# A change to a kernel

A Trainium2 kernel in raw Bass. Each change is traced through the code before it is run; then its result is given, and at the end why.

## The inputs

The reference program's inputs, by name, type and shape:

~~~text
x: float32 [4, 1024, 256]
ctx_1024: float32 [4, 77, 256]
mask_BxSxS2_bk1: bool [4, 1024, 77]
L0_attn_Wq: float32 [256, 256]
L0_attn_bq: float32 [256]
L0_attn_Wk: float32 [256, 256]
L0_attn_bk: float32 [256]
L0_attn_Wv: float32 [256, 256]
L0_attn_bv: float32 [256]
L0_attn_Wo: float32 [256, 256]
L0_attn_bo: float32 [256]
L0_attn_W_cross: float32 [16, 16, 16]
L0_attn_shift_weights: float32 [16, 8]
L0_attn_gate: float32 [16]
L0_xattn_Wq: float32 [256, 256]
L0_xattn_Wk: float32 [256, 256]
L0_xattn_Wv: float32 [256, 256]
L0_xattn_Wo: float32 [256, 256]
L0_ffn_w_gate: int32 [768, 256]
L0_ffn_w_up: int32 [768, 256]
L0_ffn_w_down: int32 [256, 768]
~~~

## The kernel

This version passes the check below. Parts that the changes do not touch are left out, as marked.

~~~python
from contextlib import ExitStack
import concourse.bass as bass
from concourse import mybir
F32 = mybir.dt.float32
F32R = mybir.dt.float32r
BF16 = mybir.dt.bfloat16
I32 = mybir.dt.int32
U8 = mybir.dt.uint8
ALU = mybir.AluOpType
ACT = mybir.ActivationFunctionType
AX = mybir.AxisListType.X
P = 128
NEG = -1.0e30
EPS = 1e-5
HG = 4
# ... lines 16 to 18 left out
def need(eng, semaphore, count):
    if count > 0:
        eng.wait_ge(semaphore, count)
def program(nc, x, ctx_t, mask_t, Wq, bq, Wk_t, bk, Wv_t, bv, Wo_t, bo, W_cross, shift_w, gate,
            xWq, xWk, xWv, xWo, gate_t, up_t, down_t, out):
    B, S, D = x.shape
# ... lines 25 to 28 left out
    KT = D // P
# ... lines 30 to 35 left out
    SK = 80
# ... lines 37 to 45 left out
    NCH = B * S // CH
# ... lines 47 to 59 left out
    with root:
# ... lines 61 to 67 left out
        bank = [root.enter_context(nc.psum_tensor(f"bank{i}", [P, 512], F32)) for i in range(8)]
# ... lines 69 to 90 left out
        def moments(v, s_sum, c, src, stat, mom, ve, sign=1.0):
            for j in range(J):
                nc.vector.bn_stats(stat[:, j], src[:, j]).then_inc(s_sum, 1)
# ... lines 94 to 104 left out
        def cut_products(dst, terms):
            n = 0
            for a, b in terms:
                for i, j in ((0, 0), (0, 1), (1, 0)):
                    mm = nc.tensor.matmul(dst, a[:, i], b[:, j], start=(n == 0), stop=(n == 3 * len(terms) - 1))
# ... lines 110 to 174 left out
        s_tr = sem("a_tr")
        s_xh = sem("a_xh")
        s_xt = sem("a_xt")
# ... lines 178 to 187 left out
        TB, QKB, VB = (0, 1), (2, 3, 4, 5), (6, 7)
# ... lines 189 to 193 left out
        def qkv_sync(sp):
            sp.dma_start(xres[:, 0], xv[0]).then_inc(ldx[0], 16)
            for t in range(KT):
                hs = slice(t * HP, (t + 1) * HP)
                with nc.allow_non_contiguous_dma(reason="gates on partitions, a few words"):
                    sp.dma_start(gt[:, t:t + 1],
                                 gate[hs].rearrange("(h a b) -> h a b", a=1, b=1).to_broadcast([HP, HD, 1])).then_inc(s_gate, 16)
            for t in range(KT):
                hs = slice(t * HP, (t + 1) * HP)
                sp.dma_start(sw[:, t, :], shift_w[hs, None, :].to_broadcast([HP, HD, MS])).then_inc(s_small, 16)
            sp.dma_start(wc[:], W_cross.rearrange("(t h) f g -> (h f) t g", t=KT)).then_inc(s_small, 16)
            with nc.allow_non_contiguous_dma(reason="biases on partitions, a few hundred words"):
                sp.dma_start(bq_c[:], bq.rearrange("(t p) -> p t", p=P)).then_inc(s_small, 16)
            sp.dma_start(ctx[:], ctx_t.rearrange("(t p) b s -> p t (b s)", p=P)).then_inc(s_ctx, 16)
            sp.dma_start(xwk[:], xWk.rearrange("(t p) n -> p t n", p=P)).then_inc(s_ctx, 16)
            sp.dma_start(xwv[:], xWv.rearrange("(t p) n -> p t n", p=P)).then_inc(s_ctx, 16)
            with nc.allow_non_contiguous_dma(reason="biases on partitions, a few hundred words"):
                sp.dma_start(qkb[:, 0, :], bk.rearrange("(t p) -> p t", p=P)).then_inc(s_wk, 16)
            sp.dma_start(bv_b[:], bv.rearrange("(a n) -> a n", a=1).to_broadcast([P, D])).then_inc(s_wv, 16)
            for c in range(2, NCH):
                sp.dma_start(xres[:, c], xv[c]).then_inc(ldx[c], 16)
            for dst, src in ((wo, Wo_t), (xwq, xWq), (xwo, xWo)):
                sp.dma_start(dst[:], src.rearrange("(t p) n -> p t n", p=P)).then_inc(s_later, 16)
            sp.dma_start(bo_b[:], bo.rearrange("(a n) -> a n", a=1).to_broadcast([P, D])).then_inc(s_later, 16)
            def chunk(c):
                b, u = c // 2, c % 2
                for n in range(4):
                    sp.wait_ge(s_lo, 4 * c + n + 1)
                    sp.dma_start(qk3[1 - n // KT, b, n % KT, :, :, u * CH:(u + 1) * CH].rearrange("c p s -> p c s"),
                                 parts[:, u, n]).then_inc(so[u], 16)
                sp.wait_ge(s_ve, 2 * c + 2)
                sp.dma_start(vs[b * GB:(b + 1) * GB, :, u * J:(u + 1) * J].rearrange("g p j c -> p g (j c)"),
                             vst[:, u].rearrange("p g j d h -> p g (j d h)")).then_inc(vo[u], 16)
                if c == 1:
                    for o in range(KT):
# ... lines 229 to 235 stand in the diff
                    load_self(sp, 0)
            for c in range(NCH):
                chunk(c)
            load_self(sp, 1)
            for u in range(2):
                sp.wait_ge(so[u], 64 * B)
# ... lines 242 to 247 stand in the diff
            nc.gpsimd.memset(ident[:], 0.0).then_inc(s_g, 1)
            nc.gpsimd.memset(mhalf[:], -0.5).then_inc(s_g, 1)
            nc.gpsimd.memset(ones[:], 1.0).then_inc(s_pad, 1)
            nc.gpsimd.memset(minus[:], -1.0).then_inc(s_pad, 1)
            g.wait_ge(s_g, 4)
            nc.gpsimd.affine_select(out=blk[:], in_=blk[:], compare_op=ALU.is_ge, fill=0.0,
                                    base=0, pattern=[[-HD, HP], [0, HD]], channel_multiplier=1).then_inc(s_g, 1)
            nc.gpsimd.affine_select(out=tau[:], in_=tau[:], compare_op=ALU.not_equal, fill=1.0,
                                    base=0, pattern=[[-1, MS], [1, P]], channel_multiplier=-1).then_inc(s_g, 1)
            nc.gpsimd.affine_select(out=ident[:], in_=ident[:], compare_op=ALU.not_equal, fill=1.0,
                                    base=0, pattern=[[-1, P]], channel_multiplier=1).then_inc(s_g, 1)
            g.wait_ge(s_g, 7)
            nc.gpsimd.affine_select(out=blk[:], in_=blk[:], compare_op=ALU.is_ge, fill=0.0,
                                    base=HD - 1, pattern=[[HD, HP], [0, HD]], channel_multiplier=-1).then_inc(s_g, 1)
            g.wait_ge(s_g, 8)
            def weight_low(raw, w, which):
                g.wait_ge(s_wh, which + 1)
                nc.gpsimd.tensor_tensor(w[:, 1], raw[:], w[:, 0].bitcast(F32), ALU.subtract).then_inc(s_kl, 1)
            nc.gpsimd.memset(kp[:], 0.0).then_inc(s_con, 1)
            power1(g, 0)
            nc.gpsimd.memset(vx[:], 0.0).then_inc(s_con, 1)
            g.wait_ge(s_con, 2)
            nc.gpsimd.memset(vx[0:S2, :, :, HD:VC], 1.0).then_inc(s_con, 1)
            weight_low(n_k, wk, 0)
            weight_low(n_v, wv, 1)
            nc.gpsimd.memset(trif[:], 0.0).then_inc(s_con, 1)
            nc.gpsimd.memset(self_[:], 0.0).then_inc(s_con, 1)
            g.wait_ge(s_con, 5)
            nc.gpsimd.affine_select(out=trif[:, 0, :], in_=trif[:, 0, :], compare_op=ALU.is_ge, fill=NEG,
                                    base=0, pattern=[[-1, P]], channel_multiplier=1).then_inc(s_con, 1)
            nc.gpsimd.affine_select(out=trif[:, 1, :], in_=trif[:, 1, :], compare_op=ALU.is_ge, fill=NEG,
                                    base=0, pattern=[[1, P]], channel_multiplier=-1).then_inc(s_con, 1)
            for part in range(3):
                nc.gpsimd.affine_select(out=self_[:], in_=self_[:], compare_op=ALU.not_equal, fill=1.0,
                                        base=-H * part, pattern=[[-HP, KT], [-1, HP], [0, HD]],
# ... lines 283 to 311 left out
        def qkv_vector(v):
# ... lines 313 to 316 left out
            def turned_low(c):
                for k in range(KT):
                    v.wait_ge(s_xh, KT * c + k + 1)
                    nc.vector.tensor_tensor(xnt[:, c % 2, 1, k], bank[TB[k]][:], xnt[:, c % 2, 0, k].bitcast(F32),
                                            ALU.subtract).then_inc(s_xt, 1)
# ... lines 322 to 348 left out
            for t in range(KT):
                v.wait_ge(s_v, n - KT + 1)
                nc.vector.tensor_scalar(mix[:, t, :], mix[:, t, :], gs[:, 1, t:t + 1], None, ALU.mult).then_inc(s_v, 1)
                n += 1
            for t in range(KT):
                v.wait_ge(s_v, n - KT + 1)
                nc.vector.scalar_tensor_tensor(
                    mix[:, t, :].rearrange("p (h g) -> p h g", h=HP),
                    wc[:, t:t + 1, :].to_broadcast([P, HP, HD]), gs[:, 0, t:t + 1],
                    mix[:, t, :].rearrange("p (h g) -> p h g", h=HP), ALU.mult, ALU.add).then_inc(s_v, 1)
                n += 1
            for t in range(KT):
                v.wait_ge(s_v, n - KT + 1 + t)
                nc.vector.tensor_tensor(ablk[:, t, :].rearrange("p (g h) -> p h g", h=HP),
                                        mix[:, t, :].rearrange("p (h g) -> p h g", h=HP),
                                        blk[:].rearrange("p (h g) -> p h g", h=HP), ALU.mult).then_inc(s_ab, 1)
            turned_low(0)
            stats1(1)
            for o in range(KT):
                ps = bank[CTXK[o]][:, 0:B * S2].rearrange("p (b s) -> p b s", b=B)
                v.wait_ge(s_kh, o + 1)
                nc.vector.tensor_tensor(kr[:, o], ps, kp[:, o, 2, :, 0:S2], ALU.subtract).then_inc(s_kp, 1)
                v.wait_ge(s_kp, 3 * o + 1)
                nc.vector.tensor_copy(kp[:, o, 1, :, 0:S2], kr[:, o]).then_inc(s_kp, 1)
                v.wait_ge(s_kp, 3 * o + 2)
                nc.vector.tensor_tensor(kp[:, o, 0, :, 0:S2], kr[:, o], kp[:, o, 1, :, 0:S2], ALU.subtract).then_inc(s_kp, 1)
            for k in range(KT):
                v.wait_ge(s_wqh, k + 1)
                nc.vector.tensor_tensor(wq[:, 1, k], bank[FOLD[k]][:, 0:D], wq[:, 0, k].bitcast(F32),
                                        ALU.subtract).then_inc(s_wl, 1)
            for c in range(NCH):
                split(c, 0)
                split(c, 1)
                if c + 1 < NCH:
                    turned_low(c + 1)
# ... lines 384 to 392 stand in the diff
                            vst[:, c % 2, :, 2 * w + i, 0:HD].rearrange("p g d h -> p g h d"),
                            bank[VB[w]][:, i * D:(i + 1) * D].rearrange("p (g h d) -> p g h d", g=GB, h=HG),
                            bv_b[:].rearrange("p (g h d) -> p g h d", g=GB, h=HG), ALU.add)
                    m.then_inc(s_ve, 1)
        def qkv_scalar(a):
            def view(w):
                return w.rearrange("(t p) n -> p t n", p=P)
            a.dma_start(n_k[:], view(Wk_t)).then_inc(s_wk, 16)
            a.dma_start(n_v[:], view(Wv_t)).then_inc(s_wv, 16)
            a.dma_start(n_q[:], view(Wq)).then_inc(s_wq, 16)
            a.dma_start(xres[:, 1], xv[1]).then_inc(ldx[1], 16)
            a.wait_ge(s_gate, 16 * KT)
            nc.scalar.activation(ge[:], gt[:], ACT.Exp, scale=-1.0).then_inc(s_a, 1)
            def normalise1(c):
                u = c % 2
                a.wait_ge(s_nm, c + 1)
                need(a, s_tr, KT * (c - 1))
                for j in range(J):
                    nc.scalar.activation(xn[:, u, j], xres[:, c, j], ACT.Identity, scale=rstd[:, u, j:j + 1],
                                         bias=negm[:, u, j:j + 1]).then_inc(s_xn, 1)
            normalise1(0)
            a.wait_ge(s_wk, 32)
            nc.scalar.activation(wk[:, 0], n_k[:], ACT.Identity).then_inc(s_wh, 1)
            a.wait_ge(s_wv, 32)
            nc.scalar.activation(wv[:, 0], n_v[:], ACT.Identity).then_inc(s_wh, 1)
            def turned(c):
                need(a, s_vm, 2 * (c - 1))
                for k in range(KT):
                    a.wait_ge(s_tr, KT * c + k + 1)
                    nc.scalar.activation(xnt[:, c % 2, 0, k], bank[TB[k]][:], ACT.Identity).then_inc(s_xh, 1)
            turned(0)
            a.wait_ge(s_con, 3)
            for o in range(KT):
                a.wait_ge(s_cx, o + 1)
                nc.scalar.activation(kp[:, o, 2, :, 0:S2],
                                     bank[CTXK[o]][:, 0:B * S2].rearrange("p (b s) -> p b s", b=B),
                                     ACT.Identity).then_inc(s_kh, 1)
            for i in range(2):
                a.wait_ge(s_cx, KT + i + 1)
                nc.scalar.activation(vx[0:S2, 2 * i:2 * i + 2, :, 0:HD],
                                     bank[CTXV[i]][0:S2, :].rearrange("p (b h d) -> p b h d", b=2, h=H),
                                     ACT.Identity).then_inc(s_vx, 1)
            a.wait_ge(s_fold, 2)
            nc.scalar.activation(qkb[:, 1, :], FOLDB, ACT.Identity).then_inc(s_a, 1)
            for k in range(KT):
                nc.scalar.activation(wq[:, 0, k], bank[FOLD[k]][:, 0:D], ACT.Identity).then_inc(s_wqh, 1)
            normalise1(1)
            def high(c, n):
                a.wait_ge(s_qk, 4 * c + n + 1)
                nc.scalar.activation(parts[:, c % 2, n, part_at(n, 0)], bank[QKB[n]][:], ACT.Identity,
                                     bias=qkb[:, n // KT, n % KT:n % KT + 1]).then_inc(s_hi, 1)
            def middle(c, n):
                a.wait_ge(s_r, 4 * c + n + 1)
                nc.scalar.activation(parts[:, c % 2, n, part_at(n, 1)], rest[:, n], ACT.Identity).then_inc(s_m, 1)
            a.wait_ge(s_a, 2)
            for c in range(NCH):
                need(a, so[c % 2], 64 * (c // 2))
                high(c, 0)
                high(c, 1)
                middle(c, 0)
                if c + 1 < NCH:
                    turned(c + 1)
                high(c, 2)
                middle(c, 1)
                high(c, 3)
                middle(c, 2)
                middle(c, 3)
                if c + 2 < NCH:
                    normalise1(c + 2)
# ... lines 462 to 467 stand in the diff
                        m = nc.tensor.transpose(bank[TB[k]][:, j * P:(j + 1) * P],
                                                xn[:, c % 2, j, k * P:(k + 1) * P], ident[:])
                    m.then_inc(s_tr, 1)
            def values(c, w):
                need(t, s_ve, 2 * (c - 1) + w + 1)
                if c == 0:
                    t.wait_ge(s_kp, 3 * KT)
                for i in range(2):
                    tok = slice((2 * w + i) * P, (2 * w + i + 1) * P)
                    m = cut_products(bank[VB[w]][:, i * D:(i + 1) * D],
                                     [(xnt[:, c % 2, :, k, tok], wv[:, :, k]) for k in range(KT)])
                m.then_inc(s_vm, 1)
            t.wait_ge(s_g, 8)
            turn(0)
            t.wait_ge(s_ctx, 16 * 3)
            for o in range(KT):
                for k in range(KT):
                    m = nc.tensor.matmul(bank[CTXK[o]][:, 0:B * S2], xwk[:, k, o * P:(o + 1) * P], ctx[:, k],
                                         start=(k == 0), stop=(k == KT - 1))
                m.then_inc(s_cx, 1)
            for i in range(2):
                for bb in range(2):
                    b = 2 * i + bb
                    for k in range(KT):
                        m = nc.tensor.matmul(bank[CTXV[i]][0:S2, bb * D:(bb + 1) * D], ctx[:, k, b * S2:(b + 1) * S2],
                                             xwv[:, k], start=(k == 0), stop=(k == KT - 1))
                m.then_inc(s_cx, 1)
            t.wait_ge(s_ab, KT)
            t.wait_ge(s_wq, 16)
            t.wait_ge(s_small, 16 * N_SMALL)
            for k in range(KT):
                for o in range(KT):
                    m = nc.tensor.matmul(bank[FOLD[k]][:, o * P:(o + 1) * P],
                                         n_q[:, o, k * P:(k + 1) * P], ablk[:, o, :], start=True, stop=True)
            m.then_inc(s_fold, 1)
            for o in range(KT):
                m = nc.tensor.matmul(FOLDB[:, o:o + 1], ablk[:, o, :], bq_c[:, o:o + 1],
                                     start=True, stop=True)
            m.then_inc(s_fold, 1)
            t.wait_ge(s_kl, 2)
            t.wait_ge(s_vx, 2)
            for c in range(NCH):
                t.wait_ge(s_xt, KT * (c + 1))
                for n in range(4):
                    need(t, s_r, 4 * (c - 1) + n + 1)
                    if c == 0 and n == KT:
                        t.wait_ge(s_wl, KT)
                        t.wait_ge(s_a, 2)
                    w_ = (wk, wq)[n // KT]
                    m = cut_products(bank[QKB[n]][:],
                                     [(w_[:, :, k, (n % KT) * P:(n % KT + 1) * P], xnt[:, c % 2, :, k]) for k in range(KT)])
# ... lines 519 to 525 stand in the diff
        def self_plan():
            mx_units, st_units, sets = [], [], []
            for half in range(2):
                for r in range(4):
                    if half:
                        mx_units += [(half, 1, r, h, 1, 0, 512, False) for h in range(HG)]
                    hb = HG // (r + 1)
                    mx_units += [(half, 2 * half, r, h, hb, half * 512, (r + 1) * P, True)
                                 for h in range(0, HG, hb)]
            for half in range(2):
                for kt in range(4 * half + 4):
                    diag = kt >= 4 * half
                    q0 = (kt % 4) * P if diag else 0
                    n = 512 - q0
                    hb = max(1, (512 // n) // 2 * 2)
                    first = len(st_units)
                    st_units += [(half, kt, h, hb, q0, n, diag) for h in range(0, HG, hb)]
                    sets.append((half, kt, first, len(st_units), kt == 0, kt == 4 * half + 3, q0, n, hb))
            return mx_units, st_units, sets
        mx_units, st_units, sets = self_plan()
        NST = len(st_units)
        n_half = sum(1 for m in mx_units if m[0] == 0)
        half_end = [max(s[3] for s in sets if s[0] == h) for h in range(2)]
        joint_end = [sets[s - s % 2 + 1][3] for s in range(len(sets))]
        ring = [("m", i) for i in range(len(mx_units))]
        ring.insert(n_half + 4, ("t", 0))
        ring.append(("t", 1))
        NMX = len(ring)
# ... lines 554 to 559 stand in the diff
            plan += [("p", s, -1) for s in range(len(sets)) if joint_end[s] - 1 == NST + u - LAG]
            plan += [("p", s, 0) for s in range(len(sets)) if joint_end[s] - 1 == u - LAG]
            if u == LATE:
                plan.append(("r", NMX - 1, 0))
            upto = max(0, u - LATE + 1) * (NMX - 1) // (NST - LATE)
            plan += [("r", n, 1) for n in range(at, upto)]
            at = upto
        LEAD = n_half + 5
        def first_plan():
            own = [("r", n, 0) for n in range(LEAD, NMX - 1)]
            order, own = own[:4], own[4:]
            ahead = [("r", n, 1) for n in range(NMX - 1)]
            for u in range(NST):
                order.append(("s", u, 0))
                order += [("p", s, 0) for s in range(len(sets)) if joint_end[s] - 1 == u - LAG]
                if u < half_end[0]:
                    upto = len(own) * (u + 1) // half_end[0] - len(own) * u // half_end[0]
                    at = len(own) * u // half_end[0]
                    order += own[at:at + upto]
                if u == half_end[0] - 1:
                    order += [("r", NMX - 1, 0)] + ahead[:6]
                    ahead = ahead[6:]
                if u >= half_end[0]:
                    w, n = u - half_end[0], NST - half_end[0]
                    order += ahead[len(ahead) * w // n:len(ahead) * (w + 1) // n]
            return order
        side[0] = "right"
        stq, stk, va = [], [], []
        def place_self(scope, n):
            for i in range(len(stq), len(stq) + n):
                stq.append(sb(scope, f"stq{i}", [P, 2, HG, 512], BF16))
                stk.append(sb(scope, f"stk{i}", [P, HG, S], BF16))
                va.append(sb(scope, f"va{i}", [P, NKT, VC, HG]))
        self_right = root.enter_context(ExitStack())
        pm = sb(self_right, "pm", [P, 3, HG, 4])
        mxv = sb(self_right, "mxv", [P, HG * 4])
# ... lines 596 to 603 left out
        s_mxf = sem("b_mxf")
        s_mxe = sem("b_mxe")
# ... lines 606 to 614 left out
        def load_self(eng, g):
# ... lines 616 to 621 left out
            for slot, first, number in Q_RUNS:
                for c in range(2):
                    eng.dma_start(stq[n][HD * slot:HD * (slot + number), c],
                                  qk3[0, b, i // 2, first:first + number, :, c * 512:(c + 1) * 512]
                                  .rearrange("c (r h) s -> (c r) h s", h=HP)[:, heads]).then_inc(ld[n], 16)
            for slot, first, number in K_RUNS:
                eng.dma_start(stk[n][HD * slot:HD * (slot + number)],
                              qk3[1, b, i // 2, first:first + number]
                              .rearrange("c (r h) s -> (c r) h s", h=HP)[:, heads]).then_inc(ld[n], 16)
            eng.dma_start(va[n][:].rearrange("p n d h -> p n (d h)"), vs[g]).then_inc(ld[n], 16)
        def self_sync(sp):
            def maxima(g, c):
                sp.wait_ge(s_mxe, g * NMX + ring.index(("t", c)) + 1)
                sp.dma_start(stq[g % NB][R:RM, c].rearrange("a h q -> a (h q)"),
                             mrow[:, g % 2, c]).then_inc(md[g % 2][c], 16)
            def store(g):
                b, i = g // GB, g % GB
                sp.wait_ge(s_u, 2 * g + 2)
                for h in range(HG):
                    row = HD * (HG * (i % 2) + h)
                    sp.dma_start(oall[row:row + HD, b, i // 2],
                                 u_out[h * VW:h * VW + HD, g % 2]).then_inc(us[g % 2], 16)
                rows = S // DT * HG
                sp.dma_start(den[rows * i:rows * (i + 1), b],
                             u_out[HD:P:VW, g % 2].rearrange("a (c t) -> a c t", t=DT)).then_inc(us[g % 2], 16)
            maxima(0, 0)
            for g in range(G):
                maxima(g, 1)
                if g == 0:
                    for i in range(2, NB):
                        load_self(sp, i)
                if g:
                    store(g - 1)
                    if g + NB - 1 < G:
                        sp.wait_ge(s_pv, g * NST)
                        load_self(sp, g + NB - 1)
                if g + 1 < G:
                    maxima(g + 1, 0)
                b = g // GB - 1
                if b >= 0 and g % GB == 2:
                    store_shares(sp, b)
                if b >= 0 and g % GB == 3:
                    load_shares(sp, b)
            store(G - 1)
        def self_gpsimd(g):
            g.wait_ge(s_later, 16 * 4)
            for c in range(NCH):
                for j in range(J):
                    g.wait_ge(s_mxe, 2 * NMX + 16 * (J * c + j))
# ... lines 671 to 681 stand in the diff
                    return
                half, k, r, h0, hb, _, w, _ = mx_units[m]
                nc.vector.tensor_reduce(pm[:, k, h0:h0 + hb, r],
                                        src[:, 0:hb * w].rearrange("p (h w) -> p h w", h=hb),
                                        AX, ALU.max).then_inc(s_mxe, 1)
                if m == n_half - 1 or m == len(mx_units) - 1:
                    parts_of_max(g, half, N)
            def parts_of_max(g, c, N):
                v.wait_ge(s_mxe, N + 1)
                m = pm[:, c].rearrange("p h r -> p (h r)")
                if c:
                    nc.vector.tensor_tensor(mxv[:], m, pm[:, 2].rearrange("p h r -> p (h r)"), ALU.max).then_inc(s_cmb, 1)
                    v.wait_ge(s_cmb, 3 * g + 2)
                    m = mxv[:]
# ... lines 696 to 703 stand in the diff
                item(g, NMX - 1)
                if g + 1 < G:
                    for n in range(NMX - 1):
                        item(g + 1, n)
                b = g // GB - 1
                if b >= 0 and g % GB == 1:
                    shares(v, b)
            mid_early_vector(v)
        def self_scalar(a):
            def outputs(g, c):
                if c == 0:
                    need(a, us[g % 2], NOUT * (g // 2))
                a.wait_ge(s_pv, g * NST + half_end[c])
                nc.scalar.activation(u_out[:, g % 2, c * 512:(c + 1) * 512], bank[PVB[c]][:],
                                     ACT.Identity).then_inc(s_u, 1)
            for g in range(G):
                for u, (half, kt, h0, hb, q0, n, diag) in enumerate(st_units):
                    U = g * NST + u
                    a.wait_ge(s_st, U + 1)
                    need(a, s_pv, U + 1 - NPS)
                    nc.scalar.activation(prob[:, U % NPS, 0:hb * n], bank[STB[U % NSB]][:, 0:hb * n],
                                         ACT.Exp).then_inc(s_ex, 1)
                    if u == half_end[0] + LAG + 2:
                        outputs(g, 0)
# ... lines 728 to 741 stand in the diff
                                        mt[:, m].rearrange("p t m -> p (t m)"), identb[:]).then_inc(s_mxf, 1)
                    return
                half, k, r, h0, hb, k0, w, diag = mx_units[m]
                for h in range(hb):
                    mm = nc.tensor.matmul(dst[:, h * w:(h + 1) * w],
                                          stq[i][0:R, half, h0 + h, r * P:(r + 1) * P],
                                          stk[i][0:R, h0 + h, k0:k0 + w],
                                          start=(h == 0), stop=not diag, skip_group_check=True)
                if diag:
                    mm = nc.tensor.matmul(dst[:, 0:hb * w].rearrange("p (h w) -> p h w", h=hb)[:, :, w - P:w],
                                          identb[:], tri_q[:, 0:hb], start=False, stop=True, skip_group_check=True)
                mm.then_inc(s_mxf, 1)
            def scores(g, u):
                i, U = g % NB, g * NST + u
                half, kt, h0, hb, q0, n, diag = st_units[u]
                if g < NB and u == 0:
                    t.wait_ge(s_set[g], 16)
                if u == 0 or u == half_end[0]:
                    t.wait_ge(md[g % 2][half], 16 * (g // 2 + 1))
                need(t, s_ex, U + 1 - NSB)
                dst = bank[STB[U % NSB]]
                for h in range(hb):
                    mm = nc.tensor.matmul(dst[:, h * n:(h + 1) * n],
                                          stk[i][0:RM, h0 + h, kt * P:(kt + 1) * P], stq[i][0:RM, half, h0 + h, q0:q0 + n],
                                          start=(h == 0), stop=not diag, skip_group_check=True)
                if diag:
                    mm = nc.tensor.matmul(dst[:, 0:hb * n].rearrange("p (h n) -> p h n", h=hb)[:, :, 0:P],
                                          identb[:], tri_k[:, 0:hb], start=False, stop=True, skip_group_check=True)
                mm.then_inc(s_st, 1)
            def products(g, s):
                half, kt, first, end, fresh, last, q0, n, hb = sets[s]
                if fresh:
                    need(t, s_u, 2 * g + half - 1)
                t.wait_ge(s_ex, g * NST + end)
                for h in range(HG):
                    mm = nc.tensor.matmul(bank[PVB[half]][h * VW:h * VW + VC, q0:512], va[g % NB][:, kt, :, h],
# ... lines 778 to 785 stand in the diff
            t.wait_ge(s_ve, 2 * NCH)
            for g in range(G):
                for what, which, ahead in plan if g else first_plan():
                    if g == G - 1 and what == "s" and which in EARLY:
                        if which == min(EARLY):
                            t.wait_ge(s_mxe, G * NMX)
                        EARLY[which](t)
                    if what == "s":
                        scores(g, which)
                    elif what == "p" and g + ahead >= 0:
                        products(g + ahead, which)
                    elif what == "r" and g + ahead < G:
                        maxima(g + ahead, which)
            for s in range(len(sets)):
                if joint_end[s] - 1 > NST - 1 - LAG:
                    products(G - 1, s)
        s_rd = sem("c_rd")
        s_rs = sem("c_rs")
        s_rl = sem("c_rl")
        s_bc = sem("c_bc")
        s_on = sem("c_on")
        s_pj = sem("c_pj")
        s_x1 = sem("c_x1_")
        cs_sum = sem("c_sum")
        cs_pow = sem("c_pow")
        cs_nm = sem("c_nm")
        cs_xn = sem("c_xn_")
        cs_tr = sem("c_tr")
        cs_xt = sem("c_xt")
        cs_q = sem("c_q")
        cs_hi = sem("c_hi")
        cs_r = sem("c_r")
        cs_m = sem("c_m")
        cs_lo = sem("c_lo")
        cso = sems("c_so", 2)
        OB, QB, BB, EB = (0, 1), (4, 5), (6, 7), 2
# ... lines 822 to 883 left out
        def early(at, fn):
            self_early[at] = fn
# ... lines 886 to 1069 left out
        def load_keys(sp):
            sp.wait_ge(s_u, 2 * G)
            for slot, first, number in K_RUNS:
                for o in range(KT):
                    sp.dma_start(xstk[HD * slot:HD * (slot + number), o * HP:(o + 1) * HP]
                                 .rearrange("p h b s -> p h (b s)"),
                                 xk3[o, first:first + number].rearrange("c (r h) s -> (c r) h s", h=HP)).then_inc(s_kx, 16)
# ... lines 1077 to 1083 left out
        def load_weight(sp, n):
            if n == 2:
                sp.wait_ge(s_fl, NPC)
            src = (gate_t, up_t, down_t)[n]
            sp.dma_start(iw[:, n % 2].rearrange("p (t n) -> p t n", n=src.shape[1]),
                         src.rearrange("(t p) n -> p t n", p=P)).then_inc(s_iw[n], 16)
# ... lines 1090 to 1107 left out
        def load_cross(sp, g):
            b, i = g // GB, g % GB
            for slot, first, number in Q_RUNS:
                for c in range(2):
                    sp.dma_start(xstq[i][HD * slot:HD * (slot + number), c],
                                 xq3[b, i // 2, first:first + number, :, c * 512:(c + 1) * 512]
                                 .rearrange("c (r h) s -> (c r) h s", h=HP)
                                 [:, HG * (i % 2):HG * (i % 2 + 1)]).then_inc(xld[i], 16)
        def cross_sync(sp, first):
# ... lines 1117 to 1120 left out
            if first:
# ... lines 1122 to 1147 left out
        def cross_vector(v, first):
            def item(N):
                kind, g, m = order2[N]
                src = bank[MXB[N % NMB]]
                v.wait_ge(xs_mxf, N + 1)
                if kind == "t":
                    nc.vector.tensor_copy(xmrow[:, g % 2, m], src[0:32, 0:P // 2].bitcast(BF16)).then_inc(xs_mxe, 1)
                elif kind == "s":
                    o = sums_of(g, m)
                    nc.vector.tensor_tensor(o, src[:], o, ALU.mult).then_inc(xs_mxe, 1)
                elif kind == "o":
                    x_ = xres[:, g, 2 * m:2 * m + 2].rearrange("p j d -> p (j d)")
                    nc.vector.tensor_tensor(x_, src[:], x_, ALU.add).then_inc(xs_mxe, 1)
                else:
                    half, r = m // 4, m % 4
                    nc.vector.tensor_reduce(xpm[:, half, :, r], src[:, 0:HG * SK].rearrange("p (h w) -> p h w", h=HG),
                                            AX, ALU.max).then_inc(xs_mxe, 1)
                    if r == 3:
                        v.wait_ge(xs_mxe, N + 1)
# ... lines 1167 to 1170 left out
            if first:
                for N in range(len(lead2)):
                    item(N)
                return
            N = len(lead2)
            for g in range(G):
                b, i = g // GB - 1, g % GB
                for u, due in enumerate(steps2[g]):
                    if b >= 0 and i == 1 and u == 4:
                        shares3(v, b)
                    for _ in due:
                        item(N)
                        N += 1
# ... lines 1184 to 1187 left out
        def cross_scalar(a):
# ... lines 1189 to 1194 left out
            for g in range(G):
                for u in range(NST2):
                    U = g * NST2 + u
# ... lines 1198 to 1207 left out
        def cross_tensor(t, first):
            def item(N):
                kind, g, m = order2[N]
                i, b = g % GB, g // GB
                dst = bank[MXB[N % NMB]]
                if kind == "m" and m == 0:
                    t.wait_ge(xld[i], 32 * len(Q_RUNS) * (b + 1))
                need(t, xs_mxe, N + 1 - NMB)
                if kind == "s":
                    t.wait_ge(s_rl2, 16 * (g // 2 + 1))
                    nc.tensor.matmul(dst[:], sel[:, m], shares_of(g), start=True, stop=True).then_inc(xs_mxf, 1)
                    return
                if kind == "o":
                    t.wait_ge(xs_mxe, place2["s", g, KT - 1] + 1)
                    project3(dst, g, m).then_inc(xs_mxf, 1)
                    return
                if kind == "t":
                    t.wait_ge(xs_mt, 2 * g + m + 1)
                    nc.tensor.transpose(dst[0:32, 0:P // 2].bitcast(BF16),
                                        xmt[:, m].rearrange("p t m -> p (t m)"), identb[:]).then_inc(xs_mxf, 1)
                    return
                for h in range(HG):
                    nc.tensor.matmul(dst[:, h * SK:(h + 1) * SK], xstq[i][0:R, m // 4, h, m % 4 * P:(m % 4 + 1) * P],
                                     xstk[0:R, i * HG + h, b], start=(h == 0), stop=False, skip_group_check=True)
                nc.tensor.matmul(dst[:, 0:HG * SK], mk[:, b, m * P:(m + 1) * P], negid[:].rearrange("k h l -> k (h l)"),
                                 start=False, stop=True, skip_group_check=True).then_inc(xs_mxf, 1)
            def scores(g, u):
# ... lines 1235 to 1239 left out
                dst = bank[STB[U % NSB]]
                q = slice(half * 512, half * 512 + 512)
                at = (i * HG + h) * B * SK + b * SK
                cols = min(P, H * B * SK - at)
                nc.tensor.matmul(dst[0:cols, :], xstk[:].rearrange("p h b s -> p (h b s)")[0:RM, at:at + cols],
                                 xstq[i][0:RM, half, h], start=True, stop=False, skip_group_check=True)
                nc.tensor.matmul(dst[0:cols, :], negid[:].rearrange("k h l -> k (h l)")[:, 0:cols], mk[:, b, q],
# ... lines 1247 to 1255 left out
            if first:
# ... lines 1257 to 1259 left out
                for N in range(len(lead2)):
                    item(N)
                return
            N = len(lead2)
            for g in range(G):
                for what, which, ahead in plan2:
                    if what == "s":
                        scores(g, which)
                    elif what == "p" and g + ahead >= 0:
                        products(g + ahead, which)
                    elif what == "r":
                        for _ in steps2[g][which]:
                            item(N)
                            N += 1
# ... lines 1274 to 1333 left out
        def project3(dst, c, w):
            for i in range(2):
                for k in range(KT):
                    mm = nc.tensor.matmul(dst[:, i * D:(i + 1) * D], sums_of(c, k)[:, (2 * w + i) * P:(2 * w + i + 1) * P],
# ... lines 1338 to 1581 left out
        xu = sb(cross_left, "xu", [P, 2, S])
        xprob = sb(cross_left, "xprob", [SK, NPS2, 512])
        iw = sb(cross_left, "iw", [P, 2, KT * HID], I32)
        xstq.append(sb(cross_left, f"xstq{GB - 1}", [P, 2, HG, 512], BF16))
        cross_left.close()
        cross.close()
        last = root.enter_context(ExitStack())
        yo = sb(last, "e_yo", [P, 2, J, D])
        exnt = sb(last, "e_xnt", [P, 2, 2, KT, CH], F32R)
        sg = sb(last, "e_sg", [P, 2, CH])
        hf = sb(last, "e_hf", [P, 2, CH])
        ht = sb(last, "e_ht", [P, 2, 2, HT, CH], F32R)
        with nc.Block() as block:
            @block.sync
            def _(sp):
                qkv_sync(sp)
                barrier(sp, 1)
                self_sync(sp)
                mid_sync(sp)
                arrive(sp)
                cross_sync(sp, True)
                sp.wait_ge(s_phase, 10)
                cross_sync(sp, False)
                ffn_sync(sp)
                barrier(sp, 3)
            @block.gpsimd
            def _(g):
                qkv_gpsimd(g)
                barrier(g, 1)
                self_gpsimd(g)
                mid_gpsimd(g)
                barrier(g, 2)
                cross_gpsimd(g)
                ffn_gpsimd(g)
                barrier(g, 3)
            @block.vector
# ... lines 1618 to 1626 stand in the diff
                v.wait_ge(s_phase, 10)
                cross_vector(v, False)
                ffn_vector(v)
                barrier(v, 3)
            @block.scalar
            def _(a):
                qkv_scalar(a)
                barrier(a, 1)
                self_scalar(a)
                mid_scalar(a)
                barrier(a, 2)
                cross_scalar(a)
                ffn_scalar(a)
                barrier(a, 3)
            @block.tensor
# ... lines 1642 to 1650 stand in the diff
                t.wait_ge(s_phase, 10)
                cross_tensor(t, False)
                ffn_tensor(t)
                barrier(t, 3)
def kernel(**inputs):
    import numpy as np
    import concourse.bacc as bacc
    from concourse.bass_utils import run_bass_kernel_spmd
    given = {name: np.asarray(a) for name, a in inputs.items()}
    hd = given["L0_attn_W_cross"].shape[1]
    def rows_first(w):
        a = w.reshape(w.shape[:-1] + (-1, P // hd, hd))
        return np.swapaxes(a, -1, -2).reshape(w.shape)
    laid = [
        ("x", given["x"]),
        ("ctx_t", given["ctx_1024"].transpose(2, 0, 1)),
        ("mask_t", given["mask_BxSxS2_bk1"].transpose(2, 0, 1)),
        ("Wq", given["L0_attn_Wq"]),
        ("bq", given["L0_attn_bq"]),
        ("Wk_t", rows_first(given["L0_attn_Wk"].T)),
        ("bk", rows_first(given["L0_attn_bk"])),
        ("Wv_t", given["L0_attn_Wv"].T),
        ("bv", given["L0_attn_bv"]),
        ("Wo_t", given["L0_attn_Wo"].T),
        ("bo", given["L0_attn_bo"]),
        ("W_cross", given["L0_attn_W_cross"]),
        ("shift_w", given["L0_attn_shift_weights"]),
        ("gate", given["L0_attn_gate"]),
        ("xWq", rows_first(given["L0_xattn_Wq"])),
        ("xWk", rows_first(given["L0_xattn_Wk"])),
        ("xWv", given["L0_xattn_Wv"]),
        ("xWo", given["L0_xattn_Wo"]),
        ("gate_t", given["L0_ffn_w_gate"].T),
        ("up_t", given["L0_ffn_w_up"].T),
        ("down_t", given["L0_ffn_w_down"].T),
# ... lines 1686 to 1696 left out
~~~

## The check

Each version is built for the chip and then run in the instruction-level simulator with its race detector on. The run must end, and the outputs must be finite and agree with the reference within bounds. A version can fail by a data race, a semaphore race, a deadlock, NaN or inf, wrong values, a read of memory that it has not written, or a refusal by the build. The simulator fills memory that was never written with NaN and refuses most reads of bytes that still belong to an earlier tile. The race detector takes semaphore waits and drains, with what follows from them, as order. Queue order serves between TensorE's matmuls and transposes, except in the row-tile case below; on another engine it does not order a compute instruction's write after an earlier compute instruction's read, whatever the distance. It also counts as data races, when nothing orders them, two engines on one PSUM bank and 32-partition quadrant, reads included; two matmuls from different row tiles of one tiling mode into one bank and quadrant; and two Pool instructions in which different Q7 cores both read or both write the same 16 partitions, the cores being counted from each operand's start partition. A wait on an engine's compute instruction covers its earlier compute instructions. Most reads of SBUF or PSUM bytes last written under another tensor's name are refused, padding included.

## Change 1, to the kernel above

~~~diff
--- before.py
+++ after.py
@@ -229,7 +229,7 @@
                         sp.wait_ge(s_kp, 3 * KT)
                         sp.dma_start(xk3[o].rearrange("c p s -> p c s"),
                                      kp[:, o].rearrange("p c b s -> p c (b s)")).then_inc(ko, 16)
-                if c == 3:
+                if c == 2:
                     for w in range(2):
                         sp.wait_ge(so[w], 64)
                         sp.wait_ge(vo[w], 16)
@@ -242,6 +242,17 @@
                 sp.wait_ge(vo[u], 16 * B)
             sp.wait_ge(ko, 16 * KT)
             sp.wait_ge(s_later, 16 * 4)
+        AHEAD_AT = {(NCH - 3, 0): 2, (NCH - 3, 1): 2, (NCH - 2, 0): 2, (NCH - 2, 1): 2, (NCH - 1, 0): 2, (NCH - 1, 1): 1}
+        N_AHEAD = sum(AHEAD_AT.values())
+        def ahead(c, w):
+            at = sum(AHEAD_AT[k] for k in AHEAD_AT if k < (c, w))
+            return range(at, at + AHEAD_AT.get((c, w), 0))
+        def tensor_ahead(t, c, w):
+            if ahead(c, w):
+                self_tensor(t, ahead(c, w))
+        def vector_ahead(v, c, w):
+            if ahead(c, w):
+                self_vector(v, ahead(c, w))
         def qkv_gpsimd(g):
             nc.gpsimd.memset(blk[:], 1.0).then_inc(s_g, 1)
             nc.gpsimd.memset(tau[:], 0.0).then_inc(s_g, 1)
@@ -384,9 +395,12 @@
                 if c + 2 < NCH:
                     stats1(c + 2)
                 split(c, 2)
+                vector_ahead(v, c, 0)
                 split(c, 3)
                 need(v, vo[c % 2], 16 * (c // 2))
                 for w in range(2):
+                    if w:
+                        vector_ahead(v, c, 1)
                     v.wait_ge(s_vm, 2 * c + w + 1)
                     for i in range(2):
                         m = nc.vector.tensor_tensor(
@@ -462,6 +476,8 @@
         def qkv_tensor(t):
             def turn(c):
                 t.wait_ge(s_xn, J * (c + 1))
+                if c > NCH - 2:
+                    t.wait_ge(s_mxe, ahead(c - 2, 1).stop)
                 for k in range(KT):
                     need(t, s_xt, KT * (c - 1) + k + 1)
                     for j in range(J):
@@ -519,7 +535,9 @@
                     m.then_inc(s_qk, 1)
                     if n == 1 and c + 1 < NCH:
                         turn(c + 1)
+                tensor_ahead(t, c, 0)
                 values(c, 0)
+                tensor_ahead(t, c, 1)
                 values(c, 1)
             t.wait_ge(s_xt, KT * NCH)
             t.wait_ge(s_r, 4 * (NCH - 1) + 1)
@@ -554,6 +572,8 @@
         NPS, LAG, LATE = 16, 3, 3
         MXB, STB, PVB = (0, 1, 2), (3, 4, 5), (6, 7)
         NMB, NSB = len(MXB), len(STB)
+        def mx_bank(N):
+            return TB[N % 2] if N < N_AHEAD else MXB[N % NMB]
         plan, at = [], 0
         for u in range(NST):
             plan.append(("s", u, 0))
@@ -671,11 +691,11 @@
                     nc.gpsimd.tensor_tensor(xres[:, c, j], xres[:, c, j], bo_b[:], ALU.add).then_inc(s_xb, 1)
             power2(g, 0)
             power2(g, 1)
-        def self_vector(v, first):
+        def self_vector(v, some):
             def item(g, n):
                 kind, m = ring[n]
                 N = g * NMX + n
-                src = bank[MXB[N % NMB]]
+                src = bank[mx_bank(N)]
                 v.wait_ge(s_mxf, N + 1)
                 if kind == "t":
                     nc.vector.tensor_copy(mrow[:, g % 2, m], src[0:32, 0:P // 2].bitcast(BF16)).then_inc(s_mxe, 1)
@@ -696,8 +716,8 @@
                 nc.vector.tensor_copy(mt[:, c, 0], m).then_inc(s_cmb, 1)
                 v.wait_ge(s_cmb, 3 * g + (3 if c else 1))
                 nc.vector.tensor_tensor(mt[:, c, 1], m, mt[:, c, 0], ALU.subtract).then_inc(s_mt, 1)
-            if first:
-                for n in range(NMX - 1):
+            if some:
+                for n in some:
                     item(0, n)
                 return
             for g in range(G):
@@ -728,14 +748,16 @@
                     if g and u == LAG + 2:
                         outputs(g - 1, 1)
             outputs(G - 1, 1)
-        def self_tensor(t, first):
+        def self_tensor(t, some):
             def maxima(g, n):
                 i, N = g % NB, g * NMX + n
                 kind, m = ring[n]
-                dst = bank[MXB[N % NMB]]
+                dst = bank[mx_bank(N)]
                 if n == 0:
                     t.wait_ge(ld[i], 16 * NLD * (g // NB + 1))
-                need(t, s_mxe, N + 1 - NMB)
+                if N < 2:
+                    t.wait_ge(s_xt, KT * (NCH - 2) + N + 1)
+                need(t, s_mxe, N if N == N_AHEAD else N - 1 if N < N_AHEAD + 2 else N + 1 - NMB)
                 if kind == "t":
                     t.wait_ge(s_mt, 2 * g + m + 1)
                     nc.tensor.transpose(dst[0:32, 0:P // 2].bitcast(BF16),
@@ -778,8 +800,8 @@
                                           prob[:, (g * NST + first + h // hb) % NPS, (h % hb) * n:(h % hb + 1) * n],
                                           start=fresh, stop=last)
                 mm.then_inc(s_pv, end - first)
-            if first:
-                for n in range(LEAD):
+            if some:
+                for n in some:
                     maxima(0, n)
                 return
             t.wait_ge(s_r, 4 * NCH)
@@ -1618,9 +1640,9 @@
             def _(v):
                 qkv_vector(v)
                 arrive(v)
-                self_vector(v, True)
+                self_vector(v, range(N_AHEAD, NMX - 1))
                 v.wait_ge(s_phase, 5)
-                self_vector(v, False)
+                self_vector(v, None)
                 mid_vector(v)
                 arrive(v)
                 cross_vector(v, True)
@@ -1642,9 +1664,9 @@
             def _(t):
                 qkv_tensor(t)
                 arrive(t)
-                self_tensor(t, True)
+                self_tensor(t, range(N_AHEAD, LEAD))
                 t.wait_ge(s_phase, 5)
-                self_tensor(t, False)
+                self_tensor(t, None)
                 mid_tensor(t)
                 arrive(t)
                 cross_tensor(t, True)
~~~

### Trace

1. The diff, in order.
 - `chunk` in sync: `load_self(sp, 0)` moves from `c == 3` to `c == 2`; semaphores `so`, `vo`, `ld[0]`.
 - New `AHEAD_AT`, `N_AHEAD`, `ahead`, `tensor_ahead`, `vector_ahead`.
 - `qkv_vector`: items after `split(c, 2)` and before the second `s_vm` wait; `s_mxf`, `s_mxe`, `pm`, `mt`.
 - `turn`: one more wait on `s_mxe` for the last chunk.
 - `qkv_tensor`: maxima before `values(c, 0)` and before `values(c, 1)`.
 - `mx_bank`: early units go to `TB`, banks 0 and 1, alternately.
 - `self_vector`, `self_tensor`: the flag becomes a range; new `s_xt` wait for `N < 2`; new counts on `s_mxe`.
 - The Block bodies pass `range(N_AHEAD, ...)` or `None`.

2. Sizes. Slices of `u * CH` and of `c * 512` over one batch give CH = 512 and S = 1024. `CTXV` covers `b = 2 * i + bb`, so B = 4 and NCH = 8. KT is 2, from `D // P` with two D-wide halves in a 512-word bank. `AHEAD_AT` becomes (5,0):2, (5,1):2, (6,0):2, (6,1):2, (7,0):2, (7,1):1, so N_AHEAD = 11. In `self_plan`, half 0 gives 1 + 2 + 4 + 4 = 11 maxima units, so n_half = 11. Half 1 gives 5 + 6 + 8 + 8 = 27. The ring is 40 long with `("t", 0)` at 15, and LEAD = 16. The early units are exactly the first half, with no transpose among them.

3. Does the earlier `load_self` read `qk3` and `vs` too soon? At c = 2, `so[0] >= 64` comes after chunk 2's stores, which also raise `so[0]`. Those stores waited for `s_lo >= 9`, hence for ScalarE's chunk 2 `high`, which follows `need(a, so[c % 2], 64 * (c // 2))`, 64. Chunk 0's four DMAs had therefore completed. `vo[0] >= 16` is protected likewise by `need(v, vo[c % 2], 16 * (c // 2))` before the values that `s_ve >= 6` covers. `so[1]` and `vo[1]` hold only chunk 1's increments, as chunk 3 is not yet issued. Both halves of batch 0 are in DRAM. The opening lines of `load_self` and the placement of `stq0` are left out, so nothing is concluded from them.

4. Python names and ranges. `self_vector` and `self_tensor` are defined before the Block bodies run. The loop name `ahead` in `self_tensor` is local there, and that function does not call the new helper. Empty ranges are false in the helpers, so chunks 0 to 4 add nothing. The post-loop ranges are 11..38 for VectorE and 11..15 for TensorE, continuing the count without a gap.

5. First trip, c = 5. TensorE issues products n = 0 and 1, `turn(6)` into banks 0 and 1, products n = 2 and 3, then maxima N = 0 and 1. N = 0 waits for `ld[0]` and for `s_xt >= KT * (NCH - 2) + 0 + 1` = 13. That is `turned_low(6)` with k = 0, which itself waited for ScalarE's `s_xh`. Both readers of bank 0 have finished. N = 1 waits for 14, the same for bank 1. VectorE runs `turned_low(6)` before `split(5, 2)` and items 0 and 1 afterwards, so these waits can be met.

6. Still c = 5. N = 2 goes to bank 0 with `need(t, s_mxe, 1)`: item 0 has been read. N = 3 goes to bank 1 with 2: item 1 has been read. VectorE takes items 2 and 3 between `w = 0` and `w = 1`, before it asks for `s_vm` 12, and TensorE issues them before `values(5, 1)`. No cycle arises.

7. Middle trip, c = 6, the turn. `turn(7)` has c > 6 and waits for `s_mxe >= ahead(5, 1).stop` = 4, so items 0 to 3 are out of banks 0 and 1. Its `need(t, s_xt, 13)` and 14 cover the previous turn. The transposes for chunk 7 may therefore enter both banks, and they raise `s_tr` to 15 and 16.

8. Who reads them? ScalarE's `turned(7)` copies `bank[TB[k]]` into `xnt[:, 1, 0, k]` and raises `s_xh`. VectorE's `turned_low(7)` reads the same bank and raises `s_xt` to 15 and 16. Both happen inside those engines' chunk 6 loops. The banks are free only at `s_xt` 15 and 16.

9. Still c = 6: after n = 2 and 3, `tensor_ahead(t, 6, 0)` gives `range(4, 6)`. N = 4 writes `bank[TB[0]]`, bank 0. Does anything hold it until `s_xt` is 15?
 - `if N < 2` is false, so the new `s_xt` wait is skipped.
 - `n == 0` is false, so there is no `ld` wait.
 - `need(t, s_mxe, N - 1)` is 3: VectorE's item 2, from its chunk 5, before `turned_low(7)`.
 - The products' `need(t, s_r, 4 * 5 + n + 1)` reach 24 at n = 3: splits of chunk 5, also before `turned_low(7)`.
 - The `s_xt` wait at the head of c = 6 is 14. The one for 16 stands at the head of c = 7.
 - `values(6, 0)` comes after the maxima and asks for `s_ve` 11 only.
 No wait reaches ScalarE's or VectorE's read of chunk 7's transposes. N = 5 into bank 1 waits for `s_mxe` 4 and lacks `s_xt` 16 in the same way.

10. Could the intervening products serve as order? They occupy only TensorE. The readers' path is `s_tr`, ScalarE, `s_xh`, VectorE, with `split(6, 0)` and `split(6, 1)` ahead of `turned_low(7)` on VectorE. The Trainium skill's page on PSUM says engines must be guarded by semaphore per bank and quadrant, and that a TensorE write meeting a ScalarE or VectorE read there is a collision. A maxima write covers all 128 partitions of bank 0, the very words being copied.

11. Remaining counts. N = 6..10 each wait for item N - 2, right for two alternating banks. By c = 7 the head wait of 16 has cleared the transposes. N = 11 enters bank 2 after `s_r >= 29` and `s_mxe >= 11`. N = 12 enters bank 0 with 11, covering item 10. N = 13 enters bank 1 with 11, covering item 9. N = 14 enters bank 2 with 12, covering item 11. Item 10 calls `parts_of_max(0, 0, 10)`, whose `s_mxe >= 11` is met by that item.

12. Forecast. The load move, the first four units and the tail close on their waits, and no deadlock cycle was found. The fault is in chunk 6: N = 4 and N = 5 write banks 0 and 1 while nothing orders them after the reads of `turn(7)`'s output. Whether the values also spoil depends on timing, but the missing order exists on every schedule, so the race detector should report it first.

Verdict before the run: it fails with a data race (chance of passing: 4 in 100).

### Result

The version failed with a data race.

~~~text
PsumBankConflict: PSUM bank conflict (core 0): Activation READ(bank0) and the earlier PE WRITE(bank0) both use PSUM bank 0, partitions 0-31, and nothing orders them: the earlier instruction is PE instruction #409 and engine Activation is only synchronized with PE instructions through #391.
Prior Instruction I-7952 :  PE Matmult out=[dt.float32@bank0_set+256:[[512, 128], [1, 128]]] in=[dt.bfloat16@tri_q_set:[[512, 128], [1, 128]], dt.bfloat16@identb_set:[[128, 128], [1, 128]]] start_tensor_calc=False stop_tensor_calc=True tile_size=(128, 128) tile_position=(0, 0)  update:S[b_mxf]++1
Current Instruction I-4701 : ACT Activation wait:S[a_tr]>=15 out=[dt.float32r@a_xnt_set+2048:[[4096, 128], [1, 512]]] in=[dt.float32@bank0_set:[[512, 128], [1, 512]], 0, 1, 0] func=ActivationFunctionType.Identity  update:S[a_xh]++1
~~~

## Trying a fix

Step 9 of the trace found this fault. PE #409 is N = 4: `r` = 2, `w` = 384, so its mask starts at column 256 of bank 0. ScalarE's read with `a_tr` >= 15 is `turned(7)`, k = 0. Its repair: `tensor_ahead` must wait for the pending turn's `s_xt`, bank 1 included.

~~~diff
--- before.py
+++ after.py
@@ -250,4 +250,6 @@
         def tensor_ahead(t, c, w):
             if ahead(c, w):
+                if c + 1 < NCH:
+                    t.wait_ge(s_xt, KT * (c + 2))
                 self_tensor(t, ahead(c, w))
         def vector_ahead(v, c, w):
~~~

At c = 6 the wait is for 16, so both reads of each bank of chunk 7's transposes precede N = 4 and N = 5. At c = 5 it is 14, and at c = 7 the head wait already holds. VectorE reaches `turned_low(7)` after `split(6, 1)`, which needs from TensorE only work issued earlier, so no cycle arises. The remaining risk is SBUF placement in left-out lines and a later fault that this one hid. Chance of passing: 85 in 100.

The patched version passed the check.

The run confirms that the data race is gone and that no deadlock or later fault follows; the patched version was not run on a chip. The patch cures the fault. It orders slightly more than the banks need: N = 0 now waits for 14 and N = 4 for 16, where 13 and 15 cover bank 0. A wait by unit in `maxima` could use those counts. What `split(6, 1)` needs rests partly on left-out lines.

## Why change 1 failed

The rule that decides the case is that two engines' accesses to one PSUM bank and quadrant need semaphore order; it stands in the check and in the Trainium skill's PSUM page. A chip would be harmed: in the order that the message gives, ACT would copy N = 4's score products instead of transposes in columns 0 to 383, and a true overlap is a collision. Before the change, maxima were written only after `t.wait_ge(s_xt, KT * NCH)`.

The trace in hindsight. Step 9 decided it, with step 8 naming the readers.

The N = 5 case in bank 1 is the same gap by the code, though the run names only bank 0. The patched version has neither. Its pass also supports the closings of steps 3, 6 and 11: the earlier `load_self`, the order without a cycle, and the counts for N = 11 to 14. Step 3 left the opening of `load_self` and the place of `stq0` open; the check found no fault there in the patched version.

To carry over. When units move into PSUM banks that another loop refills each trip, check at every trip, not only for the first units, that a wait covers all readers of the latest refill; a count of the units' own earlier items need not.
